# A change to a kernel

A Trainium2 kernel in raw Bass. Each change is traced through the code before it is run; then its result is given, and at the end why.

## The inputs

From the reference program:

~~~python
kernel_name = 'mk_adaln_d2_jaxref_r4_1f09a2'
~~~

The reference program's inputs, by name, type and shape:

~~~text
L0_attn_x: float32 [8, 512, 256]
L0_attn_W_ret: float32 [256, 256]
L0_attn_b_ret: float32 [256]
L0_attn_ln1_scale: float32 [256]
L0_attn_ln1_bias: float32 [256]
L0_attn_W1: float32 [256, 1024]
L0_attn_b1: float32 [1024]
L0_attn_W2: float32 [1024, 256]
L0_attn_b2: float32 [256]
L0_attn_ln2_scale: float32 [256]
L0_attn_ln2_bias: float32 [256]
L0_ffn_gate_w: float32 [256, 8]
L0_ffn_w1: float32 [8, 256, 128]
L0_ffn_b1: float32 [8, 128]
L0_ffn_w2: float32 [8, 128, 256]
L0_ffn_b2: float32 [8, 256]
L0_c: float32 [8, 256]
L0_wmod: float32 [256, 1536]
L1_attn_q_w: float32 [256, 256]
L1_attn_q_b: float32 [256]
L1_attn_k_w: float32 [256, 256]
L1_attn_k_b: float32 [256]
L1_attn_v_w: float32 [256, 256]
L1_attn_v_b: float32 [256]
L1_attn_o_w: float32 [256, 256]
L1_attn_o_b: float32 [256]
L1_attn_qn_scale: float32 [256]
L1_attn_kn_scale: float32 [256]
L1_ffn_sg_w: float32 [512, 256]
L1_ffn_su_w: float32 [512, 256]
L1_ffn_sd_w: float32 [256, 512]
L1_ffn_router_w: float32 [8, 256]
L1_ffn_routing_bias: float32 [8]
L1_ffn_wg: float32 [8, 512, 256]
L1_ffn_wu: float32 [8, 512, 256]
L1_ffn_wd: float32 [8, 256, 512]
L1_c: float32 [8, 256]
L1_wmod: float32 [256, 1536]
~~~

## The kernel

This version passes the check below. Parts that the changes do not touch are left out, as marked.

~~~python
from contextlib import ExitStack
import concourse.bass as bass
from concourse import mybir
F32 = mybir.dt.float32
F32R = mybir.dt.float32r
BF16 = mybir.dt.bfloat16
F16 = mybir.dt.float16
ALU = mybir.AluOpType
ACT = mybir.ActivationFunctionType
AX = mybir.AxisListType.X
P = 128
B, S, D = 8, 512, 256
NT = S // P
KC = D // P
F0 = 1024
MC = F0 // P
E = 8
F1 = 512
IC = F1 // P
H, HD = 16, 16
SA, CA, SB, CB = range(4)
# ... lines 22 to 24 left out
SIG_SCALE = 2.0 ** 14
HEAD, REST = 0, 1
PASSES = ((HEAD, HEAD), (HEAD, REST), (REST, HEAD))
def product(pe, out, terms):
    steps = [(left, right, i, j) for left, right in terms for i, j in PASSES]
    for n, (left, right, i, j) in enumerate(steps):
        last = pe.matmul(out, left(i), right(j), start=n == 0, stop=n == len(steps) - 1)
    return last
class Core:
# ... lines 34 to 36 left out
        self.hT = self.sb("hT", [P, KC, B, S])
        self.logits = self.sb("logits", [P, B, NT, E])
# ... lines 39 to 41 left out
        self.gate = self.sb("gate", [P, B, D])
        self.ident = self.sb("ident", [P, P])
# ... lines 44 to 48 left out
        self.passed = self.sem("passed")
    def sb(self, name, shape, dt=F32, ctx=None):
        return (ctx or self.ctx).enter_context(self.nc.sbuf_tensor(name, shape, dt))
    def sem(self, name):
        sem = self.nc.alloc_semaphore(name)
# ... lines 54 to 169 left out
    def gather(self, tile, tiles=range(NT)):
        for t in tiles:
            last = self.nc.vector.bn_stats(self.stats[:, t, :], tile(t))
        if t == NT - 1:
            last.then_inc(self.stats_done, 1)
    def aggregate(self, dve, b):
        dve.drain()
        for t in range(NT):
            last = self.nc.vector.bn_aggr(self.moments[:, t, :], self.stats[:, t, :])
        last.then_inc(self.moments_done, 1)
    def invert(self, pool, b):
        pool.wait_ge(self.moments_done, b + 1)
        self.nc.gpsimd.tensor_tensor(self.shifted[:], self.moments[:, :, 1], self.eps, ALU.add).then_inc(
            self.shifted_done, 1)
        pool.wait_ge(self.shifted_done, b + 1)
        self.nc.gpsimd.tensor_tensor(self.inv_std[:], self.shifted[:], self.c.neg_half[:, 0:NT], ALU.pow).then_inc(
            self.inv_done, 1)
    def apply(self, dve, b, to, tile, done):
        dve.wait_ge(self.inv_done, b + 1)
        for t in range(NT):
            last = self.nc.vector.tensor_scalar(to[:, t, :], tile(t), self.moments[:, t, 0:1], self.inv_std[:, t:t + 1],
                                                ALU.subtract, ALU.mult)
        last.then_inc(done, 1)
def transposes(pe, c, to, tiles):
    for k in range(KC):
        for t in range(NT):
            last = pe.transpose(to[:, k, t * P:(t + 1) * P], tiles[:, t, k * P:(k + 1) * P], c.ident[:])
    return last
def rows_of(ps, t):
    return ps[:, t // 2, (t % 2) * D:(t % 2 + 1) * D]
def retention_part(c, a, w_ret, w_in, w_out):
    nc = c.nc
    with ExitStack() as ctx:
        def sb(name, shape, dt=F32):
            return c.sb(name, shape, dt, ctx)
# ... lines 205 to 207 left out
        half, eps = sb("half", [P, S]), sb("ln_eps", [P, NT])
# ... lines 209 to 218 left out
        gate_scale, gate_bias, y_scaled = sb("gate_scale", [P, D]), sb("gate_bias", [P, D]), sb("y_scaled", [P, NT, D])
# ... lines 220 to 223 left out
        tables_loaded, tables_set, b_out_head = c.sem("tables_loaded"), c.sem("tables_set"), c.sem("b_out_head")
        xn_done, xT_done, h0_done, h0_split = c.sem("xn_done"), c.sem("xT_done"), c.sem("h0_done"), c.sem("h0_split")
        ret_done, sig_done, average_done = c.sem("ret_done"), c.sem("sig_done"), c.sem("average_done")
        sum_done, sumT_done, n1_done, n1T_done = c.sem("sum_done"), c.sem("sumT_done"), c.sem("n1_done"), c.sem("n1T_done")
        h1_done, h1_split, in_done, g_done = c.sem("h1_done"), c.sem("h1_split"), c.sem("in_done"), c.sem("g_done")
        hidden_split, out_done = c.sem("hidden_split"), c.sem("out_done")
        gate_rows_done, x_biased, scaled_done, x_done = (c.sem("gate_rows_done"), c.sem("x_biased"),
                                                         c.sem("scaled_done"), c.sem("x_done"))
        next_done, nextT_done = c.sem("next_done"), c.sem("nextT_done")
        next_h_done, hT_kept = c.sem("next_h_done"), c.sem("hT_kept")
        logits_done, logits_kept, sums_read = c.sem("logits_done"), c.sem("logits_kept"), c.sem("sums_read")
        COLUMNS = (("b_ret", b_ret), ("ln1_scale", ln1_scale), ("ln1_bias", ln1_bias), ("b_in", b_in))
        ROWS = (("L0_attn_ln2_scale", ln2_scale), ("L0_attn_ln2_bias", ln2_bias))
        N_TABLES = 16 * (len(COLUMNS) + len(ROWS) + 2)
# ... lines 238 to 343 left out
                def next_by_feature(b):
                    pe.wait_ge(next_done, b + 1)
                    transposes(nc.tensor, c, tp_ps, xn_next).then_inc(nextT_done, 1)
                def route(b):
                    pe.wait_ge(next_h_done, b + 1)
                    for t in range(NT):
                        for k in range(KC):
                            last = nc.tensor.matmul(tp_ps[:, 0, t * E:(t + 1) * E], h[:, k, t * P:(t + 1) * P],
                                                    gate_w[:, k, :], start=k == 0, stop=k == KC - 1)
                    last.then_inc(logits_done, 1)
# ... lines 354 to 421 left out
                def iteration(b, first=False, final=False):
                    gelu(b, range(0, 7))
                    if not first:
                        tail(b - 1)
                    gelu(b, range(7, MC))
                    if not final:
                        front(b + 1, first)
# ... lines 429 to 497 left out
                def keep_logits(b):
                    dve.wait_ge(c.start, 1)
                    dve.wait_ge(logits_done, b + 1)
                    nc.vector.tensor_copy(c.logits[:, b], tp_ps[:, 0, 0:NT * E].rearrange("p (t e) -> p t e", t=NT)
                                          ).then_inc(logits_kept, 1)
# ... lines 503 to 553 left out
        scaled, heads_done, rests_done = c.sem(name + "_scaled"), c.sem(name + "_heads"), c.sem(name + "_rests")
# ... lines 555 to 602 left out
        logits, coef = c.logits[:].rearrange("p b t e -> p (b t) e"), c.coef[:].rearrange("p b t e -> p (b t) e")
# ... lines 604 to 631 left out
        def sb(name, shape, dt=F32):
            return c.sb("e0_" + name, shape, dt, ctx)
        b_up, b_down, ones, eps = sb("b_up", [P, E]), sb("b_down", [E, D]), sb("ones", [P, 1]), sb("eps", [P, NT])
        norm = Norm(c, ctx, "e0_norm", eps[:])
        h_parts, coef = sb("h_parts", [P, 2, KC, S], F32R), sb("coef", [P, NT, E])
        coefT, acc, y = sb("coefT", [E, S]), sb("acc", [P, NT, D]), sb("y", [P, NT, D])
# ... lines 638 to 762 left out
def attention_part(c, a, w_qk, w_v, w_o):
    nc = c.nc
    PAIRS = H // 2
    VW = 3 * HD + 1
    with ExitStack() as ctx:
        def sb(name, shape, dt=F32):
            return c.sb("at_" + name, shape, dt, ctx)
        qk_bias, v_bias, o_bias = sb("qk_bias", [P, 2 * D]), sb("v_bias", [P, D]), sb("o_bias", [P, D])
        cos, sin, router_w = sb("cos", [P, NT, HD]), sb("sin", [P, NT, HD]), sb("router_w", [P, KC, E])
        eps, rms_eps = sb("eps", [P, NT]), sb("rms_eps", [P, B * NT])
        norm = Norm(c, ctx, "at_norm", eps[:])
        mean_square, inv_rms = sb("mean_square", [P, B * NT]), sb("inv_rms", [P, B, NT])
        h_parts = sb("h_parts", [P, 2, KC, S], F32R)
# ... lines 776 to 787 stand in the diff
        (tables_loaded, tables_set, ms_done, inv_rms_done, head_done, h_split, qk_done, v_done, qk_scaled, v_kept,
         cos_done, rot_done, sin_done, qk_head_done, qk_split, qkT_done, qkT_kept, v1_done, v_split, score_done, sig_done, sig_head_done,
         sig_split, av_done, sum_done, inv_done, heads_done, oT_done, o_head_done, o_split, proj_done, gated,
# ... lines 791 to 796 left out
        N_TABLES = 16 * 6
        def by_head(t):
            return wide[:, t % 2, :].rearrange("p (i h c d) -> p i h c d", i=2, h=H, c=4)
        def heads_of(v):
            return v.rearrange("p (h d) -> p h d", d=HD)
        with nc.Block() as block:
            @block.sync
            def _(sp):
                for name, to, n in (("qk_bias", qk_bias, 2 * D), ("L1_attn_v_b", v_bias, D), ("L1_attn_o_b", o_bias, D)):
                    sp.dma_start(to[:], a[name].unsqueeze(0).broadcast_to([P, n])).then_inc(tables_loaded, 16)
                sp.dma_start(cos[:], a["cos"]).then_inc(tables_loaded, 16)
                sp.dma_start(sin[:], a["sin"]).then_inc(tables_loaded, 16)
                sp.dma_start(router_w[:], a["router_w"].rearrange("(k p) e -> p k e", p=P)).then_inc(tables_loaded, 16)
# ... lines 810 to 815 stand in the diff
                nc.gpsimd.tensor_tensor(inv_rms[:].rearrange("p b t -> p (b t)"), mean_square[:], c.neg_half[:],
                                        ALU.pow).then_inc(inv_rms_done, 1)
# ... lines 818 to 878 stand in the diff
                        for k in (2 * j, 2 * j + 1):
                            last = nc.tensor.matmul(sc_ps[:, k, :], qkT[base:base + 64, 1, pair, k * P:(k + 1) * P],
# ... lines 881 to 887 stand in the diff
                        at = (n % 2) * 256 + t * 64
                        for k in range(NT):
                            for part in (sig_head, sig_rest):
                                last = nc.tensor.matmul(o_ps[:, (n // 2) % 2, at:at + VW],
                                                        part[:, n % 2, k, t * P:(t + 1) * P], v_parts[:, k, n, :],
# ... lines 893 to 977 stand in the diff
                    nc.vector.scalar_tensor_tensor(out=qk[:, buf, :], in0=a_ps[:, buf, :],
                                                   scalar=inv_rms[:, b, t:t + 1], in1=qk_bias[:], op0=ALU.mult,
                                                   op1=ALU.add).then_inc(qk_scaled, 1)
                    dve.wait_ge(qk_scaled, NT * b + t + 1)
                    src = qk[:, buf, :].rearrange("p (h d two) -> p h d two", two=2, d=HD // 2)
                    to = turned[:, buf, :].rearrange("p (h d two) -> p h d two", two=2, d=HD // 2)
                    sines = sin[:, t, :].rearrange("p (d two) -> p d two", two=2)
                    for i in range(2):
                        last = nc.vector.tensor_tensor(to[:, :, :, i], src[:, :, :, 1 - i],
# ... lines 987 to 999 stand in the diff
                    src = rotated[:, t % 2, :].rearrange("p (i h d) -> p i h d", i=2, d=HD)
                    to, of = by_head(t).bitcast(F32R), by_head(t)
                    nc.vector.tensor_tensor(to[:, 0, :, 1:4:2, :], src[:, 0].unsqueeze(2).broadcast_to([P, H, 2, HD]),
# ... lines 1003 to 1008 stand in the diff
                    buf = pair % 2
                    nc.vector.tensor_reduce(o_sum[:, buf].rearrange("p n t d -> p (n t) d"),
                                            got[:, :, 0:3 * HD].rearrange("p n (c d) -> p n d c", c=3), AX, ALU.add)
                    nc.vector.tensor_scalar(denom[:, buf, :], got[:, :, 3 * HD], SUM_EPS * SIG_SCALE, None,
                                            ALU.add).then_inc(sum_done, 1)
                    dve.wait_ge(sum_done, PAIRS * b + pair + 1)
                    nc.vector.reciprocal(inv_denom[:, buf, :], denom[:, buf, :]).then_inc(inv_done, 1)
                    dve.wait_ge(inv_done, PAIRS * b + pair + 1)
                    to = rows[:, :, 2 * pair * HD:(2 * pair + 2) * HD].rearrange("p t (n d) -> p n t d", n=2)
                    for n in range(2):
                        last = nc.vector.tensor_tensor(to[:, n], o_sum[:, buf, n],
# ... lines 1020 to 1070 stand in the diff
    with ExitStack() as ctx:
        weight_sum, inv_sum = c.sb("route_weight_sum", [P, N], ctx=ctx), c.sb("route_inv_sum", [P, N], ctx=ctx)
        biased, probs, count, chosen = (c.sb("route_" + n, [P, N, E], ctx=ctx)
# ... lines 1074 to 1076 left out
        logits, coef = c.logits[:].rearrange("p b t e -> p (b t) e"), c.coef[:].rearrange("p b t e -> p (b t) e")
# ... lines 1078 to 1097 left out
def silu_experts_part(c, a, out):
    nc = c.nc
    NX = E + 1
    CHUNK = (2 * KC * F1 + IC * D) // B
    with ExitStack() as ctx:
        def sb(name, shape, dt=F32):
            return c.sb("e1_" + name, shape, dt, ctx)
        raw, w = sb("raw", [P, B, CHUNK]), sb("w", [P, 2, 2, B, CHUNK], F32R)
        h_parts, hidden = sb("h_parts", [P, 2, KC, S], F32R), sb("hidden", [P, 2, IC, S], F32R)
        silu, gu = sb("silu", [P, 2, S]), sb("gu", [P, 2, S])
        acc, coef = sb("acc", [P, B, NT, D]), sb("coef", [P, NX * B, NT])
# ... lines 1109 to 1124 left out
        with nc.Block() as block:
# ... lines 1126 to 1137 left out
            def _(pe):
                def step(n, buf, chunks):
                    pe.wait_ge(w_split, chunks)
                    pe.wait_ge(h_split, n + 1)
                    for i in range(IC):
                        if i >= 2:
                            pe.wait_ge(gu_done, IC * n + i - 1)
                        for which, ps, done in ((0, gate_ps, gate_done), (1, up_ps, up_done)):
# ... lines 1146 to 1152 stand in the diff
                            for m, (p, r) in enumerate(PASSES):
                                last = nc.tensor.matmul(down_ps[:, t, 0:D], hidden[:, p, i, t * P:(t + 1) * P],
                                                        down_rows(buf, r, i), start=i == 0 and m == 0,
                                                        stop=i == IC - 1 and m == 2)
                    last.then_inc(down_done, 1)
# ... lines 1158 to 1164 left out
            def _(act):
                def split_weight_heads(b, buf):
                    nc.scalar.activation(w[:, buf, HEAD, b], raw[:, b], ACT.Copy).then_inc(w_head_done, 1)
                def head_of_h(b):
                    nc.scalar.activation(h_parts[:, HEAD], c.hT[:, :, b, :], ACT.Copy).then_inc(h_head_done, 1)
                def step(n, b, buf, after, more_weights):
                    def silu_of(i):
# ... lines 1172 to 1178 stand in the diff
                        act.wait_ge(gu_done, IC * n + i + 1)
                        nc.scalar.activation(hidden[:, HEAD, i, :], gu[:, i % 2, :], ACT.Copy).then_inc(hidden_head_done, 1)
                    if after is not None:
                        act.wait_ge(up_done, IC * (n + 1))
# ... lines 1183 to 1199 left out
            def _(dve):
                def split_weight_rests(m, b, buf):
                    dve.wait_ge(w_head_done, m + 1)
                    nc.vector.tensor_tensor(w[:, buf, REST, b], raw[:, b], w[:, buf, HEAD, b].bitcast(F32),
                                            ALU.subtract).then_inc(w_split, 1)
                def rest_of_h(n, b):
                    dve.wait_ge(h_head_done, n + 1)
                    nc.vector.tensor_tensor(h_parts[:, REST], c.hT[:, :, b, :], h_parts[:, HEAD].bitcast(F32),
# ... lines 1208 to 1214 stand in the diff
                                                ALU.mult).then_inc(gu_done, 1)
                    times_up(0)
                    for i in range(IC):
# ... lines 1218 to 1226 left out
                    dve.wait_ge(down_done, n + 1)
                    for t in range(NT):
                        last = nc.vector.scalar_tensor_tensor(out=acc[:, b, t, :], in0=down_ps[:, t, 0:D],
                                                              scalar=coef[:, n, t:t + 1], in1=acc[:, b, t, :],
# ... lines 1231 to 1242 stand in the diff
                dve.drain()
                for b in range(B):
                    split_weight_rests(b, b, 0)
# ... lines 1246 to 1276 left out
            w_qk = c.sb("w_qk", [P, 2, KC, 2 * D], F32R, weights)
            w_v = c.sb("w_v", [P, 2, KC, D], F32R, weights)
# ... lines 1279 to 1307 left out
    for gate, up, down in [tuple(i["L1_ffn_" + n] for n in ("sg_w", "su_w", "sd_w"))] + [
            tuple(i["L1_ffn_" + n][e] for n in ("wg", "wu", "wd")) for e in range(E)]:
# ... lines 1310 to 1332 left out
~~~

## The check

Each version is built for the chip and then run in the instruction-level simulator with its race detector on. The run must end, and the outputs must be finite and agree with the reference within bounds. A version can fail by a data race, a semaphore race, a deadlock, NaN or inf, wrong values, a read of memory that it has not written, or a refusal by the build. The simulator fills memory that was never written with NaN and refuses most reads of bytes that still belong to an earlier tile. The race detector takes semaphore waits and drains, with what follows from them, as order. Queue order serves between TensorE's matmuls and transposes, except in the row-tile case below; on another engine it does not order a compute instruction's write after an earlier compute instruction's read, whatever the distance. It also counts as data races, when nothing orders them, two engines on one PSUM bank and 32-partition quadrant, reads included; two matmuls from different row tiles of one tiling mode into one bank and quadrant; and two Pool instructions in which different Q7 cores both read or both write the same 16 partitions, the cores being counted from each operand's start partition. A wait on an engine's compute instruction covers its earlier compute instructions. Most reads of SBUF or PSUM bytes last written under another tensor's name are refused, padding included.

## Change 1, to the kernel above

~~~diff
--- before.py
+++ after.py
@@ -776,12 +776,17 @@
         qk, turned, rotated = sb("qk", [P, 2, 2 * D]), sb("turned", [P, 2, 2 * D]), sb("rotated", [P, 2, 2 * D])
         wide = sb("wide", [P, 2, 4 * S])
         qkT = sb("qkT", [P, 2, PAIRS, S], F32R)
-        v, v_left = sb("v", [P, NT, D]), sb("v_left", [P, NT, D])
+        v = sb("v", [P, NT, D])
         v_parts = sb("v_parts", [P, NT, H, VW], BF16)
-        sig_head, sig_rest = sb("sig_head", [P, 2, NT, S], F16), sb("sig_rest", [P, 2, NT, S], F16)
+        sig_head_mem, sig_rest_mem = sb("sig_head", [P, 2 * NT * D]), sb("sig_rest", [P, 2 * NT * D])
+        sig_head = sig_head_mem[:].bitcast(F16).rearrange("p (u t s) -> p u t s", u=2, t=NT)
+        sig_rest = sig_rest_mem[:].bitcast(F16).rearrange("p (u t s) -> p u t s", u=2, t=NT)
+        v_left = sig_head_mem[:, 0:NT * D].rearrange("p (t d) -> p t d", t=NT)
+        gated_rows = sig_rest_mem[:, 0:NT * D].rearrange("p (t d) -> p t d", t=NT)
+        h = sig_rest_mem[:, NT * D:].rearrange("p (k s) -> p k s", k=KC)
         o_sum, denom, inv_denom = sb("o_sum", [P, 2, 2, NT, HD]), sb("denom", [P, 2, 2 * NT]), sb("inv_denom", [P, 2, 2 * NT])
+        o_parts = sb("o_parts", [P, 2, KC, S], F32R)
         rows, gate_bias = sb("rows", [P, NT, D]), sb("gate_bias", [P, D])
-        h = qk[:].rearrange("p k s -> p k s")
         a_ps = c.psum("at_a_ps", 2, ctx)
         sc_ps = c.psum("at_sc_ps", 4, ctx)
         o_ps = c.psum("at_o_ps", 2, ctx)
@@ -810,6 +815,63 @@
                 sp.dma_start(c.gate[:], c.gates_dram[1, 0].unsqueeze(0).broadcast_to([P, B, D])).then_inc(c.constants, 16)
             @block.gpsimd
             def _(pool):
+                vh = v[:].rearrange("p t (h d) -> p (t h) d", d=HD)
+                left = v_left.rearrange("p t (h d) -> p (t h) d", d=HD)
+                v_sources = (vh, left, left)
+                def v_part(part):
+                    return v_parts[:, :, :, part * HD:(part + 1) * HD].rearrange("p t h d -> p (t h) d")
+                def bias_x(b):
+                    nc.gpsimd.tensor_tensor(gate_bias[:], c.gate[:, b, :], o_bias[:], ALU.mult).then_inc(gb_done, 1)
+                    pool.wait_ge(c.start, 1)
+                    pool.wait_ge(gb_done, b + 1)
+                    nc.gpsimd.tensor_tensor(c.x[:, b], c.x[:, b], gate_bias[:].unsqueeze(1).broadcast_to([P, NT, D]),
+                                            ALU.add).then_inc(x_biased, 1)
+                def times_cos(b, t):
+                    pool.wait_ge(qk_scaled, NT * b + t + 1)
+                    nc.gpsimd.tensor_tensor(heads_of(rotated[:, t % 2, :]), heads_of(qk[:, t % 2, :]),
+                                            cos[:, t, :].unsqueeze(1).broadcast_to([P, 2 * H, HD]),
+                                            ALU.mult).then_inc(cos_done, 1)
+                def keep_v_part(b, part):
+                    if part == 0:
+                        pool.wait_ge(v_kept, 2 * (b + 1))
+                        if not (isinstance(b, int) and b == 0):
+                            pool.wait_ge(av_done, H * b)
+                    else:
+                        pool.wait_ge(v1_done, 2 * b + part)
+                    pool.sem_inc(c.passed, 1)
+                    nc.gpsimd.tensor_copy(v_part(part), v_sources[part]).then_inc(v_split, 1)
+                def left_of_v(b, part):
+                    pool.wait_ge(v_split, 3 * b + part + 1)
+                    nc.gpsimd.tensor_tensor(left, v_sources[part], v_part(part), ALU.subtract).then_inc(v1_done, 1)
+                def sigmoid_heads(b, n):
+                    for j in range(2):
+                        if j == 0 and n >= 2:
+                            pool.wait_ge(av_done, H * b + n - 1)
+                        pool.wait_ge(sig_done, 2 * (H * b + n) + j + 1)
+                        pool.sem_inc(c.passed, 1)
+                        nc.gpsimd.tensor_scalar(sig_head[:, n % 2, 2 * j:2 * j + 2].rearrange("p t s -> p (t s)"),
+                                                wide[:, n % 2, 2 * j * S:(2 * j + 2) * S],
+                                                SIG_SCALE, 1.0, ALU.mult, ALU.mult).then_inc(sig_head_done, 1)
+                def iteration(b, after):
+                    for n in range(H):
+                        sigmoid_heads(b, n)
+                        if n == 0:
+                            bias_x(b)
+                        if after is not None and n in (13, 14):
+                            times_cos(after, n - 13)
+                    if after is not None:
+                        keep_v_part(after, 0)
+                        left_of_v(after, 0)
+                        times_cos(after, 2)
+                        keep_v_part(after, 1)
+                        times_cos(after, 3)
+                        left_of_v(after, 1)
+                    norm.invert(pool, b)
+                    if after is not None:
+                        keep_v_part(after, 2)
+                    pool.wait_ge(c.start, 1)
+                    pool.wait_ge(next_done, b + 1)
+                    nc.gpsimd.tensor_copy(c.hT[:, :, b, :], h).then_inc(hT_kept, 1)
                 pool.memset(eps[:], LN_EPS)
                 pool.memset(v_parts[:, :, :, VW - 1], 1.0).then_inc(tables_set, 1)
                 pool.wait_ge(ms_done, 1)
@@ -818,61 +880,46 @@
                 pool.wait_ge(tables_loaded, N_TABLES)
                 pool.wait_ge(c.constants, 48)
                 pool.wait_ge(tables_set, 1)
-                with pool.Fori(0, B) as b:
-                    nc.gpsimd.tensor_tensor(gate_bias[:], c.gate[:, b, :], o_bias[:], ALU.mult).then_inc(gb_done, 1)
-                    pool.wait_ge(c.start, 1)
-                    pool.wait_ge(gb_done, b + 1)
-                    nc.gpsimd.tensor_tensor(c.x[:, b], c.x[:, b], gate_bias[:].unsqueeze(1).broadcast_to([P, NT, D]),
-                                            ALU.add).then_inc(x_biased, 1)
-                    for t in range(NT):
-                        pool.wait_ge(qk_scaled, NT * b + t + 1)
-                        nc.gpsimd.tensor_tensor(heads_of(rotated[:, t % 2, :]), heads_of(qk[:, t % 2, :]),
-                                                cos[:, t, :].unsqueeze(1).broadcast_to([P, 2 * H, HD]),
-                                                ALU.mult).then_inc(cos_done, 1)
-                    pool.wait_ge(v_kept, 2 * (b + 1))
-                    pool.sem_inc(c.passed, 1)
-                    vh = v[:].rearrange("p t (h d) -> p (t h) d", d=HD)
-                    left = v_left[:].rearrange("p t (h d) -> p (t h) d", d=HD)
-                    for part, src in ((0, vh), (1, left), (2, left)):
-                        to = v_parts[:, :, :, part * HD:(part + 1) * HD].rearrange("p t h d -> p (t h) d")
-                        nc.gpsimd.tensor_copy(to, src).then_inc(v_split, 1)
-                        if part < 2:
-                            pool.wait_ge(v_split, 3 * b + part + 1)
-                            nc.gpsimd.tensor_tensor(left, src, to, ALU.subtract).then_inc(v1_done, 1)
-                            pool.wait_ge(v1_done, 2 * b + part + 1)
-                            pool.sem_inc(c.passed, 1)
-                    for n in range(H):
-                        if n >= 2:
-                            pool.wait_ge(av_done, H * b + n - 1)
-                        pool.wait_ge(sig_done, 2 * (H * b + n + 1))
-                        pool.sem_inc(c.passed, 1)
-                        nc.gpsimd.tensor_scalar(sig_head[:, n % 2].rearrange("p t s -> p (t s)"), wide[:, n % 2, :],
-                                                SIG_SCALE, 1.0, ALU.mult, ALU.mult).then_inc(sig_head_done, 1)
-                    norm.invert(pool, b)
-                    pool.wait_ge(c.start, 1)
-                    pool.wait_ge(next_done, b + 1)
-                    nc.gpsimd.tensor_copy(c.hT[:, :, b, :], h).then_inc(hT_kept, 1)
+                for t in range(NT):
+                    times_cos(0, t)
+                for part in range(3):
+                    keep_v_part(0, part)
+                    if part < 2:
+                        left_of_v(0, part)
+                with pool.Fori(0, B - 1) as b:
+                    iteration(b, b + 1)
+                iteration(B - 1, None)
             @block.tensor
             def _(pe):
-                def project(t):
-                    cols = slice(t * P, (t + 1) * P)
-                    product(nc.tensor, a_ps[:, t % 2, :],
-                            [(lambda i, k=k: h_parts[:, i, k, cols], lambda j, k=k: w_qk[:, j, k, :])
-                             for k in range(KC)]).then_inc(qk_done, 1)
-                    last = product(nc.tensor, rows_of(o_ps, t),
-                                   [(lambda i, k=k: h_parts[:, i, k, cols], lambda j, k=k: w_v[:, j, k, :])
+                def values(b, t):
+                    if t == 0:
+                        pe.wait_ge(h_split, b + 1)
+                    last = product(nc.tensor, rows_of(a_ps, t),
+                                   [(lambda i, k=k: h_parts[:, i, k, t * P:(t + 1) * P], lambda j, k=k: w_v[:, j, k, :])
                                     for k in range(KC)])
                     if t % 2:
                         last.then_inc(v_done, 1)
-                def by_feature(t):
-                    for i in range(2):
-                        for pair in range(PAIRS):
-                            n = i * PAIRS + pair
-                            last = nc.tensor.transpose(sc_ps[:, n // 4, (n % 4) * P:(n % 4 + 1) * P],
-                                                       wide[:, t % 2, n * P:(n + 1) * P], c.ident[:])
-                    last.then_inc(qkT_done, 1)
+                def queries_keys(b, t):
+                    if t < 2:
+                        pe.wait_ge(v_kept, 2 * b + t + 1)
+                    product(nc.tensor, a_ps[:, t % 2, :],
+                            [(lambda i, k=k: h_parts[:, i, k, t * P:(t + 1) * P], lambda j, k=k: w_qk[:, j, k, :])
+                             for k in range(KC)]).then_inc(qk_done, 1)
+                def by_feature(b, t, i):
+                    if i == 1:
+                        pe.wait_ge(qk_split, NT * b + t + 1)
+                        if t:
+                            pe.wait_ge(qkT_kept, NT * b + t)
+                    for pair in range(PAIRS):
+                        n = i * PAIRS + pair
+                        last = nc.tensor.transpose(sc_ps[:, n // 4, (n % 4) * P:(n % 4 + 1) * P],
+                                                   wide[:, t % 2, n * P:(n + 1) * P], c.ident[:])
+                    if i == 0:
+                        last.then_inc(qkT_done, 1)
                 def scores(b, n):
                     base, pair = 64 * (n % 2), n // 2
+                    if n == 0:
+                        pe.wait_ge(qkT_kept, NT * (b + 1))
                     for j in range(2):
                         if n >= 1:
                             pe.wait_ge(sig_done, 2 * (H * b + n) + j - 1)
@@ -881,7 +928,9 @@
                                                     qkT[base:base + 64, 0, pair, :], start=True, stop=True)
                         last.then_inc(score_done, 1)
                 def attend(b, n):
-                    pe.wait_ge(sig_split, H * b + n + 1)
+                    if n == 0:
+                        pe.wait_ge(v_split, 3 * (b + 1))
+                    pe.wait_ge(sig_split, 2 * (H * b + n + 1))
                     if n % 2 == 0 and n >= 4:
                         pe.wait_ge(heads_done, PAIRS * b + n // 2 - 1)
                     for t in range(NT):
@@ -893,85 +942,154 @@
                                                         start=k == 0 and part is sig_head,
                                                         stop=k == NT - 1 and part is sig_rest)
                     last.then_inc(av_done, 1)
-                pe.wait_ge(tables_loaded, N_TABLES)
-                pe.wait_ge(tables_set, 1)
-                with pe.Fori(0, B) as b:
-                    pe.wait_ge(h_split, b + 1)
-                    project(0)
-                    project(1)
+                def output_by_feature(b):
+                    pe.wait_ge(heads_done, PAIRS * (b + 1))
+                    transposes(nc.tensor, c, sc_ps, rows).then_inc(oT_done, 1)
+                def project(b):
                     for t in range(NT):
-                        pe.wait_ge(qk_split, NT * b + t + 1)
-                        if t:
-                            pe.wait_ge(qkT_kept, NT * b + t)
-                        by_feature(t)
-                        if t < 2:
-                            if t == 0:
-                                pe.wait_ge(v_kept, 2 * b + 1)
-                            project(t + 2)
-                    pe.wait_ge(qkT_kept, NT * (b + 1))
-                    scores(b, 0)
-                    for n in range(H):
-                        if n + 1 < H:
-                            scores(b, n + 1)
-                        if n == 0:
-                            pe.wait_ge(v_split, 3 * (b + 1))
-                        attend(b, n)
-                    pe.wait_ge(heads_done, PAIRS * (b + 1))
-                    transposes(nc.tensor, c, a_ps, rows).then_inc(oT_done, 1)
-                    pe.wait_ge(o_split, b + 1)
-                    for t in range(NT):
-                        last = product(nc.tensor, rows_of(sc_ps, t),
-                                       [(lambda i, k=k: h_parts[:, i, k, t * P:(t + 1) * P],
+                        last = product(nc.tensor, rows_of(o_ps, t),
+                                       [(lambda i, k=k: o_parts[:, i, k, t * P:(t + 1) * P],
                                          lambda j, k=k: w_o[:, j, k, :]) for k in range(KC)])
                     last.then_inc(proj_done, 1)
+                def next_by_feature(b):
                     pe.wait_ge(xn_done, b + 1)
-                    transposes(nc.tensor, c, a_ps, rows).then_inc(xT_done, 1)
+                    transposes(nc.tensor, c, o_ps, rows).then_inc(xT_done, 1)
+                def route(b):
                     pe.wait_ge(next_done, b + 1)
                     for t in range(NT):
                         for k in range(KC):
                             last = nc.tensor.matmul(o_ps[:, 0, t * E:(t + 1) * E], h[:, k, t * P:(t + 1) * P],
                                                     router_w[:, k, :], start=k == 0, stop=k == KC - 1)
                     last.then_inc(logits_done, 1)
+                def early(b, n):
+                    if 2 <= n < 6:
+                        values(b, n - 2)
+                    elif n in (9, 11):
+                        queries_keys(b, (n - 9) // 2)
+                def iteration(b, after):
+                    for n in range(H):
+                        if n + 2 < H:
+                            scores(b, n + 2)
+                        attend(b, n)
+                        if after is not None:
+                            early(after, n)
+                    if after is None:
+                        output_by_feature(b)
+                        pe.wait_ge(o_split, b + 1)
+                        project(b)
+                        next_by_feature(b)
+                        route(b)
+                        return
+                    by_feature(after, 0, 1)
+                    output_by_feature(b)
+                    queries_keys(after, 2)
+                    pe.wait_ge(o_split, b + 1)
+                    by_feature(after, 0, 0)
+                    project(b)
+                    by_feature(after, 1, 1)
+                    by_feature(after, 1, 0)
+                    queries_keys(after, 3)
+                    for t in (2, 3):
+                        by_feature(after, t, 1)
+                        by_feature(after, t, 0)
+                    next_by_feature(b)
+                    scores(after, 0)
+                    route(b)
+                    scores(after, 1)
+                    pe.wait_ge(logits_kept, b + 1)
+                pe.wait_ge(tables_loaded, N_TABLES)
+                pe.wait_ge(tables_set, 1)
+                for t in range(NT):
+                    values(0, t)
+                for t in range(NT):
+                    if t >= 2:
+                        by_feature(0, t - 2, 1)
+                        by_feature(0, t - 2, 0)
+                    queries_keys(0, t)
+                for t in (2, 3):
+                    by_feature(0, t, 1)
+                    by_feature(0, t, 0)
+                scores(0, 0)
+                scores(0, 1)
+                with pe.Fori(0, B - 1) as b:
+                    iteration(b, b + 1)
+                iteration(B - 1, None)
             @block.scalar
             def _(act):
-                with act.Fori(0, B) as b:
+                def head_of_h(b):
+                    if not (isinstance(b, int) and b == 0):
+                        act.wait_ge(c.start, 1)
+                        act.wait_ge(qk_done, NT * b)
                     nc.scalar.activation(h_parts[:, HEAD], c.hT[:, :, b, :], ACT.Copy).then_inc(head_done, 1)
-                    for t in range(NT):
-                        act.wait_ge(rot_done, NT * b + t + 1)
-                        if t >= 2:
-                            act.wait_ge(qkT_done, NT * b + t - 1)
-                        src = rotated[:, t % 2, :].rearrange("p (i h d) -> p i h d", i=2, d=HD)
-                        to = by_head(t).bitcast(F32R)
-                        nc.scalar.activation(to[:, 0, :, 0:3:2, :], src[:, 0].unsqueeze(2).broadcast_to([P, H, 2, HD]),
-                                             ACT.Copy)
-                        nc.scalar.activation(to[:, 1, :, 0:2, :], src[:, 1].unsqueeze(2).broadcast_to([P, H, 2, HD]),
-                                             ACT.Copy).then_inc(qk_head_done, 1)
-                        act.wait_ge(qkT_done, NT * b + t + 1)
-                        for n in range(4):
-                            last = nc.scalar.activation(
-                                qkT[:, n // 2, (n % 2) * 4:(n % 2) * 4 + 4, t * P:(t + 1) * P],
-                                sc_ps[:, n, :].rearrange("p (g s) -> p g s", g=4), ACT.Copy)
-                        last.then_inc(qkT_kept, 1)
-                    for n in range(H):
+                def queries_keys_heads(b, t):
+                    act.wait_ge(rot_done, NT * b + t + 1)
+                    if t >= 2:
+                        act.wait_ge(qkT_done, NT * b + t - 1)
+                    elif not (isinstance(b, int) and b == 0):
+                        act.wait_ge(sig_split, 2 * (H * b - 1 + t))
+                    src = rotated[:, t % 2, :].rearrange("p (i h d) -> p i h d", i=2, d=HD)
+                    to = by_head(t).bitcast(F32R)
+                    nc.scalar.activation(to[:, 0, :, 0:3:2, :], src[:, 0].unsqueeze(2).broadcast_to([P, H, 2, HD]),
+                                         ACT.Copy)
+                    nc.scalar.activation(to[:, 1, :, 0:2, :], src[:, 1].unsqueeze(2).broadcast_to([P, H, 2, HD]),
+                                         ACT.Copy).then_inc(qk_head_done, 1)
+                def keep_by_feature(b, t):
+                    act.wait_ge(qkT_done, NT * b + t + 1)
+                    for n in range(4):
+                        last = nc.scalar.activation(
+                            qkT[:, n // 2, (n % 2) * 4:(n % 2) * 4 + 4, t * P:(t + 1) * P],
+                            sc_ps[:, n, :].rearrange("p (g s) -> p g s", g=4), ACT.Copy)
+                    last.then_inc(qkT_kept, 1)
+                def sigmoids(b, n):
+                    for j in range(2):
                         if n >= 2:
-                            act.wait_ge(sig_split, H * b + n - 1)
-                        for j in range(2):
-                            act.wait_ge(score_done, 2 * (H * b + n) + j + 1)
-                            nc.scalar.activation(wide[:, n % 2, j * 2 * S:(j + 1) * 2 * S],
-                                                 sc_ps[:, 2 * j:2 * j + 2, :].rearrange("p n s -> p (n s)"),
-                                                 ACT.Sigmoid, scale=float(HD) ** -0.5).then_inc(sig_done, 1)
+                            act.wait_ge(sig_split, 2 * (H * b + n - 2) + j + 1)
+                        act.wait_ge(score_done, 2 * (H * b + n) + j + 1)
+                        nc.scalar.activation(wide[:, n % 2, j * 2 * S:(j + 1) * 2 * S],
+                                             sc_ps[:, 2 * j:2 * j + 2, :].rearrange("p n s -> p (n s)"),
+                                             ACT.Sigmoid, scale=float(HD) ** -0.5).then_inc(sig_done, 1)
+                def output_head(b):
                     act.wait_ge(oT_done, b + 1)
-                    nc.scalar.activation(h_parts[:, HEAD], a_ps[:], ACT.Copy).then_inc(o_head_done, 1)
+                    nc.scalar.activation(o_parts[:, HEAD], sc_ps[:, 0:KC, :], ACT.Copy).then_inc(o_head_done, 1)
+                def modulate(b):
                     act.wait_ge(c.start, 1)
                     act.wait_ge(xT_done, b + 1)
                     for k in range(KC):
-                        last = nc.scalar.activation(h[:, k, :], a_ps[:, k, :], ACT.Identity,
+                        last = nc.scalar.activation(h[:, k, :], o_ps[:, k, :], ACT.Identity,
                                                     bias=c.mod[:, 1, SB, k, bass.ds(b, 1)],
                                                     scale=c.mod[:, 1, CB, k, bass.ds(b, 1)])
                     last.then_inc(next_done, 1)
+                def iteration(b, after):
+                    for n in range(H):
+                        sigmoids(b, n)
+                        if after is not None and n == 1:
+                            head_of_h(after)
+                    if after is not None:
+                        queries_keys_heads(after, 0)
+                    output_head(b)
+                    if after is not None:
+                        queries_keys_heads(after, 1)
+                        keep_by_feature(after, 0)
+                        queries_keys_heads(after, 2)
+                        keep_by_feature(after, 1)
+                        queries_keys_heads(after, 3)
+                        keep_by_feature(after, 2)
+                        keep_by_feature(after, 3)
+                    modulate(b)
+                head_of_h(0)
+                for t in range(NT):
+                    queries_keys_heads(0, t)
+                    keep_by_feature(0, t)
+                with act.Fori(0, B - 1) as b:
+                    iteration(b, b + 1)
+                iteration(B - 1, None)
             @block.vector
             def _(dve):
-                def scale_and_turn(b, t):
+                def rest_of_h(b):
+                    dve.wait_ge(head_done, b + 1)
+                    nc.vector.tensor_tensor(h_parts[:, REST], c.hT[:, :, b, :], h_parts[:, HEAD].bitcast(F32),
+                                            ALU.subtract).then_inc(h_split, 1)
+                def rotate(b, t):
                     dve.wait_ge(c.start, 1)
                     dve.wait_ge(qk_done, NT * b + t + 1)
                     buf = t % 2
@@ -987,13 +1105,15 @@
                                                        sines[:, :, i].unsqueeze(1).broadcast_to([P, 2 * H, HD // 2]),
                                                        ALU.mult)
                     last.then_inc(sin_done, 1)
+                def add_turned(b, t):
+                    buf = t % 2
                     dve.wait_ge(sin_done, NT * b + t + 1)
                     dve.wait_ge(cos_done, NT * b + t + 1)
                     nc.vector.tensor_tensor(rotated[:, buf, :], rotated[:, buf, :], turned[:, buf, :],
                                             ALU.add).then_inc(rot_done, 1)
                 def keep_values(b, half):
                     dve.wait_ge(v_done, 2 * b + half + 1)
-                    nc.vector.tensor_tensor(v[:, 2 * half:2 * half + 2, :], o_ps[:, half, :].rearrange("p (t d) -> p t d", t=2),
+                    nc.vector.tensor_tensor(v[:, 2 * half:2 * half + 2, :], a_ps[:, half, :].rearrange("p (t d) -> p t d", t=2),
                                             v_bias[:].unsqueeze(1).broadcast_to([P, 2, D]), ALU.add).then_inc(v_kept, 1)
                 def rests(b, t):
                     dve.wait_ge(qk_head_done, NT * b + t + 1)
@@ -1003,6 +1123,13 @@
                                             of[:, 0, :, 0:3:2, :], ALU.subtract)
                     nc.vector.tensor_tensor(to[:, 1, :, 2:4, :], src[:, 1].unsqueeze(2).broadcast_to([P, H, 2, HD]),
                                             of[:, 1, :, 0:2, :], ALU.subtract).then_inc(qk_split, 1)
+                def sigmoid_rests(b, n):
+                    for j in range(2):
+                        dve.wait_ge(sig_head_done, 2 * (H * b + n) + j + 1)
+                        nc.vector.scalar_tensor_tensor(out=sig_rest[:, n % 2, 2 * j:2 * j + 2].rearrange("p t s -> p (t s)"),
+                                                       in0=wide[:, n % 2, 2 * j * S:(2 * j + 2) * S], scalar=SIG_SCALE,
+                                                       in1=sig_head[:, n % 2, 2 * j:2 * j + 2].rearrange("p t s -> p (t s)"),
+                                                       op0=ALU.mult, op1=ALU.subtract).then_inc(sig_split, 1)
                 def sum_parts(b, pair):
                     dve.wait_ge(av_done, H * b + 2 * pair + 2)
                     got = o_ps[:, pair % 2, :].rearrange("p (n w) -> p n w", w=64)
@@ -1020,51 +1147,83 @@
                                                        inv_denom[:, buf, n * NT:(n + 1) * NT].unsqueeze(2).broadcast_to(
                                                            [P, NT, HD]), ALU.mult)
                     last.then_inc(heads_done, 1)
+                def output_rest(b):
+                    dve.wait_ge(o_head_done, b + 1)
+                    nc.vector.tensor_tensor(o_parts[:, REST], sc_ps[:, 0:KC, :], o_parts[:, HEAD].bitcast(F32),
+                                            ALU.subtract).then_inc(o_split, 1)
+                def update_x(b):
+                    dve.wait_ge(proj_done, b + 1)
+                    nc.vector.tensor_tensor(gated_rows, o_ps[:].rearrange("p n (t d) -> p (n t) d", d=D),
+                                            c.gate[:, b, :].unsqueeze(1).broadcast_to([P, NT, D]),
+                                            ALU.mult).then_inc(gated, 1)
+                    dve.wait_ge(c.start, 1)
+                    dve.wait_ge(gated, b + 1)
+                    dve.wait_ge(x_biased, b + 1)
+                    nc.vector.tensor_tensor(c.x[:, b], c.x[:, b], gated_rows, ALU.add).then_inc(x_done, 1)
+                    dve.wait_ge(c.start, 1)
+                    dve.wait_ge(x_done, b + 1)
+                    norm.gather(lambda t: c.x[:, b, t, :])
+                    norm.aggregate(dve, b)
+                def normalise(b):
+                    norm.apply(dve, b, rows, lambda t: c.x[:, b, t, :], xn_done)
+                def keep_logits(b):
+                    dve.wait_ge(c.start, 1)
+                    dve.wait_ge(logits_done, b + 1)
+                    nc.vector.tensor_copy(c.logits[:, b], o_ps[:, 0, 0:NT * E].rearrange("p (t e) -> p t e", t=NT)
+                                          ).then_inc(logits_kept, 1)
+                def early(b, n):
+                    if n == 1:
+                        rest_of_h(b)
+                    elif n in (4, 6):
+                        keep_values(b, (n - 4) // 2)
+                    elif n in (11, 13):
+                        rotate(b, (n - 11) // 2)
+                    elif n in (14, 15):
+                        add_turned(b, n - 14)
+                def iteration(b, after):
+                    for n in range(H):
+                        sigmoid_rests(b, n)
+                        if n % 2 == 1 and n >= 3:
+                            sum_parts(b, n // 2 - 1)
+                        if after is not None:
+                            early(after, n)
+                    if after is not None:
+                        rests(after, 0)
+                    sum_parts(b, PAIRS - 1)
+                    if after is None:
+                        output_rest(b)
+                        update_x(b)
+                        normalise(b)
+                        keep_logits(b)
+                        dve.wait_ge(hT_kept, b + 1)
+                        return
+                    output_rest(b)
+                    rests(after, 1)
+                    rotate(after, 2)
+                    add_turned(after, 2)
+                    update_x(b)
+                    rests(after, 2)
+                    rotate(after, 3)
+                    add_turned(after, 3)
+                    normalise(b)
+                    rests(after, 3)
+                    keep_logits(b)
+                    dve.wait_ge(hT_kept, b + 1)
                 nc.vector.tensor_scalar(mean_square[:], c.square_sum[:].rearrange("p b t -> p (b t)"), 1.0 / D, RMS_EPS,
                                         ALU.mult, ALU.add).then_inc(ms_done, 1)
                 dve.wait_ge(inv_rms_done, 1)
                 dve.wait_ge(tables_loaded, N_TABLES)
                 dve.wait_ge(c.constants, 48)
-                with dve.Fori(0, B) as b:
-                    dve.wait_ge(head_done, b + 1)
-                    nc.vector.tensor_tensor(h_parts[:, REST], c.hT[:, :, b, :], h_parts[:, HEAD].bitcast(F32),
-                                            ALU.subtract).then_inc(h_split, 1)
-                    for t in range(NT):
-                        scale_and_turn(b, t)
-                        if t % 2:
-                            keep_values(b, t // 2)
-                        rests(b, t)
-                    for n in range(H):
-                        dve.wait_ge(sig_head_done, H * b + n + 1)
-                        nc.vector.scalar_tensor_tensor(out=sig_rest[:, n % 2].rearrange("p t s -> p (t s)"),
-                                                       in0=wide[:, n % 2, :], scalar=SIG_SCALE,
-                                                       in1=sig_head[:, n % 2].rearrange("p t s -> p (t s)"),
-                                                       op0=ALU.mult, op1=ALU.subtract).then_inc(sig_split, 1)
-                        if n % 2 == 1 and n >= 3:
-                            sum_parts(b, n // 2 - 1)
-                    sum_parts(b, PAIRS - 1)
-                    dve.wait_ge(o_head_done, b + 1)
-                    nc.vector.tensor_tensor(h_parts[:, REST], a_ps[:], h_parts[:, HEAD].bitcast(F32),
-                                            ALU.subtract).then_inc(o_split, 1)
-                    dve.wait_ge(proj_done, b + 1)
-                    gated_rows = v
-                    nc.vector.tensor_tensor(gated_rows[:], sc_ps[:, 0:2, :].rearrange("p n (t d) -> p (n t) d", d=D),
-                                            c.gate[:, b, :].unsqueeze(1).broadcast_to([P, NT, D]),
-                                            ALU.mult).then_inc(gated, 1)
-                    dve.wait_ge(c.start, 1)
-                    dve.wait_ge(gated, b + 1)
-                    dve.wait_ge(x_biased, b + 1)
-                    nc.vector.tensor_tensor(c.x[:, b], c.x[:, b], gated_rows[:], ALU.add).then_inc(x_done, 1)
-                    dve.wait_ge(c.start, 1)
-                    dve.wait_ge(x_done, b + 1)
-                    norm.gather(lambda t: c.x[:, b, t, :])
-                    norm.aggregate(dve, b)
-                    norm.apply(dve, b, rows, lambda t: c.x[:, b, t, :], xn_done)
-                    dve.wait_ge(c.start, 1)
-                    dve.wait_ge(logits_done, b + 1)
-                    nc.vector.tensor_copy(c.logits[:, b], o_ps[:, 0, 0:NT * E].rearrange("p (t e) -> p t e", t=NT)
-                                          ).then_inc(logits_kept, 1)
-                    dve.wait_ge(hT_kept, b + 1)
+                rest_of_h(0)
+                keep_values(0, 0)
+                keep_values(0, 1)
+                for t in range(NT):
+                    rotate(0, t)
+                    add_turned(0, t)
+                    rests(0, t)
+                with dve.Fori(0, B - 1) as b:
+                    iteration(b, b + 1)
+                iteration(B - 1, None)
 def sigmoid_router(c, a):
     nc = c.nc
     N = B * NT
@@ -1146,7 +1305,7 @@
                             product(nc.tensor, ps[:, i % 2, :],
                                     [(lambda p, k=k: gate_up(buf, p, k, which, i),
                                       lambda p, k=k: h_parts[:, p, k, :]) for k in range(KC)]).then_inc(done, 1)
-                    pe.wait_ge(acc_done, n)
+                    pe.wait_ge(acc_done, n + 1)
                     for i in range(IC):
                         pe.wait_ge(hidden_split, IC * n + i + 1)
                         for t in range(NT):
@@ -1172,7 +1331,7 @@
                         act.wait_ge(gate_done, IC * n + i + 1)
                         nc.scalar.activation(silu[:, i % 2, :], gate_ps[:, i % 2, :], ACT.Silu).then_inc(silu_done, 1)
                     silu_of(0)
-                    act.wait_ge(down_done, n)
+                    act.wait_ge(acc_done, n + 1)
                     for i in range(IC):
                         if i + 1 < IC:
                             silu_of(i + 1)
@@ -1208,7 +1367,10 @@
                                             ALU.subtract).then_inc(h_split, 1)
                 def step(n, b, buf, after, more_weights):
                     def times_up(i):
-                        dve.wait_ge(hidden_split, IC * n + max(i - 1, 0))
+                        if i < 2:
+                            dve.wait_ge(acc_done, n + 1)
+                        else:
+                            dve.wait_ge(hidden_split, IC * n + i - 1)
                         dve.wait_ge(silu_done, IC * n + i + 1)
                         dve.wait_ge(up_done, IC * n + i + 1)
                         nc.vector.tensor_tensor(gu[:, i % 2, :], silu[:, i % 2, :], up_ps[:, i % 2, :],
@@ -1231,12 +1393,12 @@
                                                               op0=ALU.mult, op1=ALU.add)
                     last.then_inc(acc_done, 1)
                 def finish(b):
-                    dve.wait_ge(acc_done, b + E * B + 1)
+                    dve.wait_ge(acc_done, b + E * B + 2)
                     nc.vector.tensor_tensor(acc[:, b], acc[:, b], c.gate[:, b, :].unsqueeze(1).broadcast_to([P, NT, D]),
                                             ALU.mult).then_inc(y_done, 1)
                     dve.wait_ge(y_done, b + 1)
                     nc.vector.tensor_tensor(c.x[:, b], c.x[:, b], acc[:, b], ALU.add).then_inc(x_done, 1)
-                nc.vector.memset(acc[:], 0.0)
+                nc.vector.memset(acc[:], 0.0).then_inc(acc_done, 1)
                 nc.vector.memset(coef[:, 0:B, :], 1.0)
                 nc.vector.tensor_copy(coef[:, B:, :].rearrange("p (e b) t -> p (b t) e", e=E),
                                       c.coef[:].rearrange("p b t e -> p (b t) e"))
~~~

### Trace

1. Hunks in order.
- 776: `v_left`, `gated_rows` and `h` become views of `sig_head_mem` and `sig_rest_mem`; `o_parts` is new.
- 810/818 (Pool): work for batch `after` is interleaved; `sigmoid_heads` runs in halves, so `sig_head_done` counts 32 per batch.
- 818/881/893 (PE): values go to `a_ps`, output transposes to `sc_ps`, projection and next transposes to `o_ps`; `sig_split` counts are doubled.
- 893 (ACT): `head_of_h(after)` runs early; `o_parts` head; `modulate` reads `o_ps`.
- 987 to 1020 (DVE): `add_turned` split off, `sigmoid_rests` in halves, interleaved tail.
- 1146 to 1231 (experts): the memset increments `acc_done`; four waits change.

2. Space, per partition. `v_left` goes (4096 B). `sig_head` and `sig_rest` stay at 8192 B each (2·4·256·4). `o_parts` adds 2·2·512·4 = 8192 B. Net growth is 4 KiB; the total cannot be formed, since allocations are left out.

3. Aliases. F16 slot 0 is bytes 0 to 4095 and slot 1 is bytes 4096 to 8191. So `v_left` is `sig_head` slot 0, `gated_rows` is `sig_rest` slot 0, and `h` is `sig_rest` slot 1. Each view carries its parent's name.
- `left_of_v(1,0)` overwrites `sig_head` slot 0. It waits for `v_split`≥4, which follows `keep_v_part(1,0)` and its `av_done`≥16. All attends of batch 0 are done, and they waited for `sig_split`≥32, so the DVE reads are done too.
- `sigmoid_heads(1,0)` overwrites `left`, last read by Pool in `keep_v_part(1,2)` (`v_split`=6). It waits for `sig_done`≥33, which needs `scores(1,0)`. That comes after `next_by_feature(0)` and `xn_done`, then `inv_done` from `norm.invert`, which is issued before `keep_v_part(after, 2)`. This chain does not cover the copy.
- Does another wait cover it? Between the two Pool instructions stands the `hT` copy with `.then_inc(hT_kept, 1)`. DVE waits on `hT_kept`, but Pool does not. The check's "A wait on an engine's compute instruction covers its earlier compute instructions" helps only through a chain that reaches Pool.

4. Chains into `sigmoid_heads(1,0)`, j=0. Its only wait is `sig_done`≥33, because `n >= 2` is false.
- ACT `sigmoids(1,0)` follows `modulate(0)` and waits for `score_done`≥33. Its other waits were `c.start`, `xT_done`, `qkT_done`, `rot_done`, `oT_done` and `sig_split`.
- PE issues `scores(1,0)` after `xn_done`≥1 and `qkT_kept`≥8, with `qk_split`≥8 before that. On DVE, `rests(1,3)` follows `normalise(0)`, whose latest Pool wait is `inv_done`≥1. `cos_done`≥8 is earlier still.
- PE's wait `v_split`≥6 sits in `attend(1,0)`, after `scores(1,0..2)`. That attend needs `sig_split`≥34 and so comes after the write in question.
- Pool's own `next_done`≥1 comes from ACT `modulate(0)`, which leads back to `xn_done` and `inv_done` only.
- Pool never waits for `v_split`≥6; `left_of_v` runs for parts 0 and 1 only, giving waits of 4 and 5.
- The write `sig_head[:, 0, 0:2]` covers bytes 0 to 2047, inside `left`, which `tensor_copy(v_part(2), v_sources[2])` reads. Only Pool queue order lies between them, and the check states that this does not order a write after an earlier read "whatever the distance".

5. The prologue. `keep_v_part(0,2)` reads `left` (`v_split`=3). The next Pool compute instruction is `sigmoid_heads(0,0)`, j=0, which waits for `sig_done`≥1.
- That chain is `score_done`≥1, `qkT_kept`≥4, `qkT_done`≥4, `qk_split`≥4, `qk_head_done`, `rot_done`≥4, `cos_done`≥4. In the prologue all four `times_cos(0, t)` precede every `keep_v_part`, so `cos_done` covers none of them.
- Between them stand only the `Fori` entry and `pool.sem_inc(c.passed, 1)`. No printed line drains Pool there. The Trainium skill, "PSUM — Partial Sum Buffer", states that a sequencer-only instruction waits for dispatch and not for completion, so the increment gives no order.
- The Trainium skill, "GPSIMD Engine Reference", states that completion gates only what waits on the instruction's semaphore and does not hold back the next Pool instruction.
- In the old code `v_left` was its own tensor, so this pair did not exist. It is a write after an unordered read on `sig_head_mem`, before batch 0's first attend.

6. Could anything stop the run earlier? Prologue counts: PE `values(0,0..3)` gives `v_done` 1, 2, and DVE `keep_values` gives `v_kept` 1, 2. `queries_keys(0,0)` waits for `v_kept`≥1 for bank 0 and `(0,1)` waits for ≥2 for bank 1. `queries_keys(0,2)` follows `by_feature(0,0,1)` with `qk_split`≥1, which follows `rotate(0,0)`, the reader of bank 0. ACT `keep_by_feature(0,0)` needs `qkT_done`≥1, then `rot_done`≥2 arrives without a cycle. The prologue runs through.

7. Loop progress. PE `scores(0,2)` needs `sig_done`≥3. ACT `head_of_h(1)` needs `qk_done`≥4, already met. `values(1,0)` at n=2 needs `h_split`≥2, from DVE n=1. `queries_keys(1,0)` at n=9 needs `v_kept`≥3, from n=4.
- Tail: `rests(1,0)` needs `qk_head_done`≥5, which needs `rot_done`≥5 and `sig_split`≥30. `add_turned(1,0)` needs `cos_done`≥5, from Pool n=13.
- `output_by_feature(0)` needs `heads_done`≥8, given after `rests(1,0)`. Pool `times_cos(1,2)` needs `rotate(1,2)`, which needs `qk_done`≥7 and not `norm.invert`. No cycle appears.

8. PSUM in the tail.
- `by_feature(1,0,1)` writes `sc_ps` banks 2, 3 (n = 8 to 15) after `attend(0,15)`, whose `sig_split`≥32 implies `sig_done`≥32.
- `output_by_feature` writes banks 0, 1; `by_feature(1,0,0)` rewrites them after `o_split`≥1.
- `project` writes `o_ps` after `heads_done`≥8; `next_by_feature` after `xn_done`, which follows `gated`; `route` after `next_done`; the next attend after `logits_kept`.
- `values(1,0)` writes `a_ps` bank 0, last read by `rotate(0,2)`; `h_split`≥2 is a later DVE instruction and covers it.

9. Other aliases. `gated_rows` is written after `proj_done`, which follows all attends. `h` is written after `xT_done`. `sigmoid_rests(1,·)` rewrites both after DVE's `hT_kept`≥1, `logits_done`≥1 and `x_done`≥1. Those pairs are ordered.

10. Experts. After step n, `acc_done` = n+2, so the wait `n + 1` means step n−1 has accumulated, which implies `down_done`≥n. For n=0 it means the memset. `finish(b)` with `b + E*B + 2` matches step 64+b, and the last value is 73 = 1 + 72 steps. The counts agree.

11. Weighing. The build shows no new illegal operand, and no deadlock was found. The missing order in step 5 holds on every schedule and is met first, at batch 0, head 0; step 4 repeats it in each later batch. The riskiest assumption is that loop entry adds no drain, and no printed line shows one. The expected result is a data race between the Pool copy from `left` and the Pool write of `sig_head` slot 0.

Verdict before the run: it fails with a data race (chance of passing: 10 in 100).

### Result

The version failed with a data race.

~~~text
RaceCondition: Single-core race (core 0)
WRITE(at_sig_head) without proper synchronization with prior op READ(at_sig_head) which is Pool instruction #150, but this WRITE is only synchronized with Pool instructions through #149.
Prior Instruction I-2454 :  PL TensorCopy out=[dt.bfloat16@at_v_parts_set+32:[[3136, 128], [49, 64], [1, 16]]] in=[dt.float32@at_sig_head_set:[[2048, 128], [1, 1024]]]  update:S[at_v_split]++1
Current Instruction I-2468 :  PL TensorScalarPtr out=[dt.float16@at_sig_head_set:[[4096, 128], [1, 1024]]] in=[dt.float32@at_wide_set:[[4096, 128], [1, 1024]], 16384, 1] op0=AluOpType.mult reverse0=False op1=AluOpType.mult reverse1=False apply_transpose=False is_tensor_scalar_addr=False is_scalar_tensor_tensor=False is_tensor_tensor_scan=False negate_second_output=False  update:S[at_sig_head_done]++1
~~~

## Trying a fix

Step 5 found this. I-2454 (Pool #150), writing `at_v_parts_set+32`, is `keep_v_part` with part 2; I-2468 is the j = 0 write of `sigmoid_heads` at n = 0. Synchronization stops at #149. Pool must wait for `v_split` at `3 * (b + 1)`, which also cures step 4.

~~~diff
--- before.py
+++ after.py
@@ -846,4 +846,6 @@
                 def sigmoid_heads(b, n):
                     for j in range(2):
+                        if j == 0 and n == 0:
+                            pool.wait_ge(v_split, 3 * (b + 1))
                         if j == 0 and n >= 2:
                             pool.wait_ge(av_done, H * b + n - 1)
~~~

`v_split` rises by three per batch, all on Pool before head 0 of that batch, so the wait is met and orders both halves after the copy. Later increments follow the wait, and no space is added. The other views, `gated_rows` and `h`, are guarded by `x_done`, `logits_done` and `hT_kept`. The remaining risk is a second race in the reordered tail or experts that this one hid, or a rule touching left-out lines. Chance of passing: 84 in 100.

The patched version passed the check.

The run confirms that nothing else in this version fails the check, the reordered tail and the experts included; the patched version was not run on a chip. The patch cures the reported fault. It gives up only that the first `sig_head` write of a batch may be issued while the last copy from `left` is unfinished, and it keeps every part of the change. The four expert waits had no run of their own.

## Why change 1 failed

The deciding rule is the check's: on Pool, queue order does not order a write after an earlier read. Before the change Pool did not wait for that copy before its first `sig_head` write either; `v_left` being its own tensor protected it.

Harm on a chip is not run and not settled. The Trainium skill, "GPSIMD Engine Reference", warns of reads across Q7 cores and has each core finish its share before the next instruction. Here each core touches the same partitions in both instructions, so likely only the checker objects.

The trace in hindsight. Step 5 decided it, on the alias found in step 3; both hold. The list of ACT's other waits in step 4 leaves out the `qk_done`≥4 of `head_of_h(1)`, a PE count from the prologue that does not reach the copy.

The doubt in step 11 is settled for the simulator: nothing between the two instructions drained Pool. The space total skipped in step 2, which needed left-out lines, proved harmless, since the build went through.

The repeat for later batches in step 4 was likely not reached, as the run stopped at the first race. The patched version does not have it, since the added wait gives 6 for batch 1. The GPSIMD passage cited in step 5 says what a completion orders; the finding rests on the check's rule.

To carry over. When a change folds a scratch tensor into another tensor's bytes, find the last access under each role and the first write under the other, in the prologue and across the loop edge. Require order that covers that access, even when both instructions sit on the Pool queue: a drain, or a wait, direct or through a chain, on its own increment or on that of a later compute instruction of the same engine.
